# A change to a kernel

A Trainium2 kernel in raw Bass. Each change is traced through the code before it is run; then its result is given, and at the end why.

## The inputs

From the reference program:

~~~python
kernel_name = 'mk_gnn_preln_d2_gnn_r8_896af3'
_drawn_inputs = setup_inputs
def setup_inputs(seed: int=0):
    np.random.seed(seed)
    _w = jnp.asarray
    def _rec_inputs():
        import jax
        import jax.numpy as jnp
        _gk = jax.random.key(seed)
        x = -8.776e-05 + 1 * jax.random.normal(jax.random.fold_in(_gk, 1), (1250, 512), jnp.float32)
        _s = jax.random.randint(jax.random.fold_in(_gk, 2), (20000,), 0, 1250, jnp.int32)
        _d = jax.random.randint(jax.random.fold_in(_gk, 3), (20000,), 0, 1250, jnp.int32)
        _loop = jnp.arange(1250, dtype=jnp.int32)
        src = jnp.concatenate([_s, _d, _loop])
        dst = jnp.concatenate([_d, _s, _loop])
        _o = jnp.argsort(dst, stable=True)
        src = src[_o]
        dst = dst[_o]
        edge_weight = jax.random.uniform(jax.random.fold_in(_gk, 13), (41250,), jnp.float32, 0.0, 0.999998)
        return (x, src, dst, edge_weight)
    x, src, dst, edge_weight = _rec_inputs()
    def _L0_gnn_setup():
        import jax, jax.numpy as jnp
        import numpy as np
        N_NODES = 1250
        N_EDGES = 20000
        D_FEAT = 512
        OUT_CH = 512
        key = jax.random.key(seed)
        k1, k2, k3, k4 = jax.random.split(key, 4)
        x = jax.random.normal(k1, (N_NODES, D_FEAT), dtype=jnp.float32)
        edge_index = jax.random.randint(k2, (N_EDGES, 2), 0, N_NODES, dtype=jnp.int64)
        W = jax.random.normal(k3, (OUT_CH, 2 * D_FEAT), dtype=jnp.float32) / np.sqrt(2 * D_FEAT)
        b = jax.random.normal(k4, (OUT_CH,), dtype=jnp.float32) * 0.01
        return {'x': x, 'edge_index': edge_index, 'num_local_nodes': N_NODES, 'W': W, 'b': b}
    _L0_gnn_all = _L0_gnn_setup()
    _L0_gnn_in = {k: v for k, v in _L0_gnn_all.items() if k in ('W', 'b')}
    del _L0_gnn_all
    def _L1_gnn_setup():
        import jax, jax.numpy as jnp
        import numpy as np
        N_NODES = 12500
        N_EDGES = 50000
        IN_FT = 512
        OUT_FT = 512
        key = jax.random.key(seed)
        k_feat, k_ei, k_ew, k_w, k_a = jax.random.split(key, 5)
        feat = jax.random.normal(k_feat, (N_NODES, IN_FT), dtype=jnp.float32)
        edge_index = jax.random.randint(k_ei, (2, N_EDGES), 0, N_NODES, dtype=jnp.int64)
        edge_weight = jax.random.uniform(k_ew, (N_EDGES,), dtype=jnp.float32)
        bound = float(np.sqrt(6.0 / (IN_FT + OUT_FT)))
        W = jax.random.uniform(k_w, (OUT_FT, IN_FT), dtype=jnp.float32, minval=-bound, maxval=bound)
        alpha = jnp.array(0.25, dtype=jnp.float32)
        return {'feat': feat, 'edge_index': edge_index, 'edge_weight': edge_weight, 'num_nodes': N_NODES, 'W': W, 'alpha': alpha}
    _L1_gnn_all = _L1_gnn_setup()
    _L1_gnn_in = {k: v for k, v in _L1_gnn_all.items() if k in ('W', 'alpha')}
    del _L1_gnn_all
    return {'x': x, 'src': src, 'dst': dst, 'edge_weight': edge_weight, 'L0_gnn_W': _L0_gnn_in['W'], 'L0_gnn_b': _L0_gnn_in['b'], 'L1_gnn_W': _L1_gnn_in['W'], 'L1_gnn_alpha': _L1_gnn_in['alpha']}
def setup_inputs(seed=0):
    import zlib
    import numpy as np
    out = dict(_drawn_inputs(seed))
    spreads = {}
    factors = {'L0_gnn_b': 3.811}
    for name, (base, spread) in spreads.items():
        noise = np.random.default_rng([zlib.crc32(name.encode()), seed]).standard_normal(out[name].shape)
        drawn = base * np.exp(spread * noise) if base else spread * noise
        out[name] = jnp.asarray(drawn.astype(out[name].dtype))
    for name, factor in factors.items():
        out[name] = (out[name] * factor).astype(out[name].dtype)
    return out
~~~

## The kernel

This version passes the check below. Parts that the changes do not touch are left out, as marked.

~~~python
from contextlib import ExitStack
import concourse.bass as bass
from concourse import mybir
ALU = mybir.AluOpType
ACT = mybir.ActivationFunctionType
AX = mybir.AxisListType
F32 = mybir.dt.float32
F32R = mybir.dt.float32r
BF16 = mybir.dt.bfloat16
F16 = mybir.dt.float16
I32 = mybir.dt.int32
U16 = mybir.dt.uint16
# ... lines 13 to 17 left out
NBLK = N // BN
NBKT = NBLK * NBLK
EROWS = 125
ECOLS = E // EROWS
# ... lines 22 to 25 left out
NBP = NBLK // 2
NMIX = NBLK * NBP
MGRP = -(-NMIX // GRP)
# ... lines 29 to 42 left out
CHUNK = 66
NCHUNK = ECOLS // CHUNK
PICK = 7
NPICK = -(-NBKT // PICK)
HCOLS = 11
KINDS = ["AADADADADAVDADAADADADAADADADVADAD" * 2] * (NCHUNK - 1) + ["DAADVADADAV" * 6]
PE_COLS = [(k, c) for k in range(NCHUNK) for c in range(CHUNK) if KINDS[k][c] != "D"]
DMA_COLS = [(k, c) for k in range(NCHUNK) for c in range(CHUNK) if KINDS[k][c] == "D"]
FIRST = [sum(at < k for at, _ in PE_COLS) for k in range(NCHUNK + 1)]
ACT_BEFORE = [sum(KINDS[k][c] == "A" for k, c in PE_COLS[:q]) for q in range(len(PE_COLS))]
DVE_BEFORE = [sum(KINDS[k][c] == "V" for k, c in PE_COLS[:q]) for q in range(len(PE_COLS))]
BATCH = 14
BATCHES_OF = [range(k * BATCH, len(DMA_COLS), 2 * BATCH) for k in range(2)]
SENT = [sum(min(BATCH, len(DMA_COLS) - n) for n in BATCHES_OF[k]) for k in range(2)]
# ... lines 57 to 63 stand in the diff
UNROLL = 4
TURNS = (NGRP - 4) // UNROLL
REST = 2 + TURNS * UNROLL
KC = D // P
# ... lines 68 to 71 left out
IN_RANGE = "the offsets come from counts of started blocks and buckets, 1 to 10 or 100 by construction"
assert EROWS * ECOLS == E and NCHUNK * CHUNK == ECOLS and ECOLS % HCOLS == 0 and CHUNK % 2 == 0
assert 2 * NCHUNK == NBLK and UNROLL % 2 == 0 and GRP % 2 == 0 and NT * TILE <= 2 * MID_SLOT < UPPER
def build(nc, x, src, dst, edge_weight, w0, b0, w1, alpha, out):
    rows_dram = nc.dram_tensor("edge_rows", [2, AGRP, GRP * P], BF16).ap()
    table_dram = nc.dram_tensor("edge_table", [1 + P * NT, TABLE_FIELDS], F32).ap()
    with ExitStack() as top:
        def sb(name, shape, dt, scope=top, side="left"):
            return scope.enter_context(nc.sbuf_tensor(name, shape, dt, side=side))
        def sem(name):
            return top.enter_context(nc.semaphore(name))
        S = sb("S", [P, NBLK, D], F32)
        ident = sb("ident", [P, P], F32)
# ... lines 85 to 105 left out
        with ExitStack() as early:
            w_in = sb("w_in", [P, KC, 2 * D], F32, early, "right")
            zeros = sb("zeros", [P, NT, TABLE_FIELDS], F32, early, "right")
            def early_sb(name, shape, dt):
                return sb(name, shape, dt, early, "right")
            ones = early_sb("ones", [P, P], F32)
            before = early_sb("before", [P, P], F32)
            same_col = early_sb("same_col", [HCOLS * NBLK, HCOLS], F32)
            same_blk = early_sb("same_blk", [HCOLS * NBLK, NBLK], F32)
            masked = early_sb("masked", [HCOLS * NBLK, NBLK, HCOLS], F32)
            by_col = early_sb("by_col", [HCOLS * NBLK, NBLK], F32)
            spread_sum = early_sb("spread_sum", [HCOLS * NBLK, NBLK, NBLK], F32)
            zt = early_sb("zt", [EROWS, NBKT], F32)
            tiles_of = early_sb("tiles_of", [EROWS, NBKT], F32)
            tiles_to = early_sb("tiles_to", [EROWS, NBKT], F32)
# ... lines 121 to 132 stand in the diff
        scope_ab = ExitStack()
        a_hi = sb("a_hi", [BN, NBLK * D], F32R, scope_ab, "right")
        a_lo = sb("a_lo", [BN, NBLK * D], F32R, scope_ab, "right")
        b_hi = sb("b_hi", [BN, NBLK * D], F32R, scope_ab, "right")
        b_lo = sb("b_lo", [BN, NBLK * D], F32R, scope_ab, "right")
        with ExitStack() as scope:
            def sb1(name, shape, dt, where=scope):
                return sb(name, shape, dt, where)
# ... lines 141 to 153 left out
            with ExitStack() as ranks:
                hot = sb1("hot", [EROWS + 3, NBKT, CHUNK], BF16, ranks)
            with ExitStack() as back:
# ... lines 157 to 159 left out
                started = sb1("started", [NBKT, PURE], F32, back)
                odd = sb1("odd", [P, MIXC], F32, back)
                spare_d = sb1("spare_d", [P, NT], F32, back)
            hot_room = sb1("hot_room", [P, NBKT * CHUNK], BF16)
            weight_all = raw[:, :, W_AT]
            iota = sb1("iota", [P, NT + 1], F32)
# ... lines 166 to 176 stand in the diff
            row_no = sb1("row_no", [EROWS, ECOLS], I32)
            mix_no = sb1("mix_no", [EROWS, ECOLS], F32)
            in_mix = sb1("in_mix", [EROWS, CHUNK], BF16)
            bkt_small = sb1("bkt_small", [NBKT, 8], F32)
            w0T = [sb1(f"w0T_{part}", [P, 2 * KC, D], F32R) for part in ("hi", "lo")]
# ... lines 182 to 184 left out
            h1T = [sb1(f"h1T_{part}", [P, KC, BN + 1], F32R) for part in ("hi", "lo")]
# ... lines 186 to 190 left out
            total_ps = psum[0:EROWS, 1, 0:NBKT]
            base_col_ps = psum[0:NBKT, 1, 128:129]
            HALF = CHUNK // 2
            def count_ps(k):
                return [psum[0:NBLK, bank, 0:HALF * NBLK] for bank in ((0, 2) if k == 1 else (4, 5))]
# ... lines 196 to 200 left out
            x_in = [sem(f"x_in{part}") for part in range(2)]
            w_loaded = sem("w_loaded")
            small_in = sem("small_in")
            consts = sem("consts")
# ... lines 205 to 221 left out
            started_ready = sem("started_ready")
            tables_ps = sem("tables_ps")
            counted = sem("counted")
# ... lines 225 to 231 stand in the diff
            slot_bases = sem("slot_bases")
            rows_in = sem("rows_in")
            hot_made = sem("hot_made")
            prefixed = sem("prefixed")
            planes_clear = sem("planes_clear")
            picked = sem("picked")
# ... lines 238 to 263 left out
            with nc.Block() as block:
                @block.sync
                def _(sp):
                    for rows in SPLIT:
                        sp.dma_start(src_i[rows], src.rearrange("(p c) -> p c", p=EROWS)[rows]).then_inc(src_in, 16)
                    for part, blocks in enumerate(X_PARTS):
                        for rows in SPLIT:
                            sp.dma_start(S[rows, blocks], x.rearrange("(b p) d -> p b d", p=BN)[rows, blocks]).then_inc(x_in[part], 16)
                        if part == 0:
                            sp.dma_start(w_in[:], w0.rearrange("(o p) i -> p o i", p=P)).then_inc(w_loaded, 16)
                    sp.dma_start(bias_row[:], b0.rearrange("(a d) -> a d", a=1)).then_inc(small_in, 16)
                    sp.dma_start(alpha_t[:], alpha.rearrange("(a d) -> a d", a=1).to_broadcast([P, 1])).then_inc(small_in, 16)
# ... lines 276 to 290 stand in the diff
                    sp.dma_start(raw.rearrange("p t f -> p (t f)"),
                                 table_dram[1:1 + P * NT].rearrange("(p t) f -> p (t f)", p=P)).then_inc(table_in, 16)
                    sp.wait_ge(table_in, 16)
                    sp.wait_ge(small_in, 32)
                @block.gpsimd
                def _(pool):
                    steps = [0]
                    def own(ins):
                        steps[0] += 1
                        ins.then_inc(pool_own, 1)
                        pool.wait_ge(pool_own, steps[0])
                    pool.iota(iota[:], [[1, NT + 1]], base=0, channel_multiplier=0,
                              allow_small_or_imprecise_dtypes=True).then_inc(consts, 1)
                    own(pool.memset(ones[:], 1.0))
                    pool.affine_select(out=ident[:], in_=ones[:], compare_op=ALU.is_equal, fill=0.0, base=0,
                                       pattern=[[-1, P]], channel_multiplier=1).then_inc(consts, 1)
                    own(pool.affine_select(out=before[:], in_=ones[:], compare_op=ALU.is_gt, fill=0.0, base=0,
                                           pattern=[[1, P]], channel_multiplier=-1))
# ... lines 309 to 316 stand in the diff
                              allow_small_or_imprecise_dtypes=True).then_inc(consts, 1)
                    pool.tensor_copy(ones_r[:], ones[0:2, :]).then_inc(ones_row_r, 1)
                    own(pool.memset(all_one, 1.0))
                    own(pool.tensor_scalar(t1, n_bkt, -(NBLK - 1) / 2, 1.0 / NBLK, ALU.add, ALU.mult))
                    own(pool.tensor_scalar(t2, t1, MAGIC, None, ALU.add))
                    own(pool.tensor_scalar(t3, t2, -MAGIC, -float(NBLK), ALU.add, ALU.mult))
                    own(pool.tensor_tensor(t1, n_bkt, t3, ALU.add))
                    own(pool.tensor_scalar(t2, t1, -1.0, 1.0, ALU.mult, ALU.add))
                    own(pool.tensor_scalar(src_start, t2, 0.0, None, ALU.max))
                    pool.tensor_scalar(dst_coef, src_start, -float(NBLK), 1.0, ALU.mult, ALU.add).then_inc(table_coef, 1)
# ... lines 327 to 330 left out
                    pool.tensor_tensor(fields[:, :, CODE_AT + 2], weight[:], fields[:, :, CODE_AT + 1],
                                       ALU.subtract).then_inc(fields_ready, 1)
                    pool.wait_ge(small_in, 32)
                    own(pool.tensor_copy(bias_part[0][:], bias_row[:]))
                    own(pool.tensor_tensor(bias_part[1][:], bias_row[:], bias_part[0][:].bitcast(F32), ALU.subtract))
# ... lines 336 to 339 left out
                    for n, (k, at) in enumerate(DMA_COLS):
                        c = k * CHUNK + at
# ... lines 342 to 351 left out
                    pool.tensor_tensor(weight_l[:], weight_all, weight_h[:].bitcast(F32), ALU.subtract)
                @block.vector
                def _(dve):
                    steps = [0]
                    def own(ins):
                        steps[0] += 1
                        ins.then_inc(vstep, 1)
                        dve.wait_ge(vstep, steps[0])
                    def hot_of_block(k, s):
                        cols = slice(k * CHUNK, (k + 1) * CHUNK)
                        dve.tensor_tensor(hot[0:EROWS, s * NBLK:(s + 1) * NBLK, :], dig_d[:, :, cols],
# ... lines 363 to 391 stand in the diff
                        cols = slice(k * CHUNK, (k + 1) * CHUNK)
# ... lines 393 to 399 stand in the diff
                        own(dve.tensor_scalar(quotient, slot[:], -(TILE - 1) / 2, 1.0 / TILE, ALU.add, ALU.mult))
                        own(dve.tensor_scalar(whole, quotient, MAGIC, -MAGIC, ALU.add, ALU.add))
                        own(dve.tensor_tensor(after, whole, upper, ALU.subtract))
                        dve.scalar_tensor_tensor(out=at, in0=whole, scalar=-float(TILE), in1=slot[:], op0=ALU.mult, op1=ALU.add)
                        dve.tensor_scalar(in_mix[:], after, float(MID_TILE), None, ALU.is_equal)
                        own(dve.scalar_tensor_tensor(out=tile, in0=after, scalar=float(MID_TILE), in1=whole, op0=ALU.is_le, op1=ALU.add))
                        own(dve.copy_predicated(tile, in_mix[:].bitcast(U16), mix_no[:, cols]))
                        dve.scalar_tensor_tensor(out=row_no[:, cols], in0=at, scalar=float(NT), in1=tile, op0=ALU.mult,
                                                 op1=ALU.add).then_inc(slots_ready, 1)
                    def column(q):
                        k, at = PE_COLS[q]
                        r = q % RING
                        c = k * CHUNK + at
# ... lines 413 to 418 left out
                        else:
                            shape = [EROWS, PIECES, TILE]
                            dve.scalar_tensor_tensor(out=lane_piece[r][:], in0=iota[0:EROWS, 0:TILE].unsqueeze(1).to_broadcast(shape),
                                                     scalar=lane[:, k % 2, at:at + 1],
                                                     in1=fields[:, c, PIECE_AT:PIECE_AT + PIECES].unsqueeze(2).to_broadcast(shape),
                                                     op0=ALU.is_equal, op1=ALU.mult).then_inc(dve_pieces, 1)
                    def low_of_h(b):
                        dve.wait_ge(hT_hi, b + 1)
                        dve.tensor_tensor(h1T[1][:, :, 0:BN], turn_ps, h1T[0][:, :, 0:BN].bitcast(F32),
                                          ALU.subtract).then_inc(hT_lo, 1)
# ... lines 429 to 434 left out
                    own(dve.tensor_scalar(blk_a[:], node_f[:], -(BN - 1) / 2, 1.0 / BN, ALU.add, ALU.mult))
# ... lines 436 to 440 left out
                    dve.wait_ge(consts, 2)
                    by = ident[0:HCOLS * NBLK, 0:HCOLS * NBLK].rearrange("p (s c) -> p s c", s=NBLK)
                    dve.tensor_reduce(same_col[:], by.rearrange("p s c -> p c s"), AX.X, ALU.add).then_inc(dconst, 1)
                    dve.tensor_reduce(same_blk[:], by, AX.X, ALU.add).then_inc(dconst, 1)
# ... lines 445 to 448 left out
                    own(dve.tensor_scalar(pair_of, blk[:, 1, :], -0.5, 0.5, ALU.add, ALU.mult))
                    own(dve.tensor_scalar(pair_of, pair_of, MAGIC, 1.0 - MAGIC, ALU.add, ALU.add))
                    dve.scalar_tensor_tensor(out=mix_no[:], in0=blk[:, 0, :], scalar=float(NBP), in1=pair_of, op0=ALU.mult, op1=ALU.add)
# ... lines 452 to 454 left out
                    own(dve.tensor_tensor(masked[:], hist_ps.rearrange("p (d c) -> p d c", d=NBLK),
                                          same_col[:].unsqueeze(1).to_broadcast(shape), ALU.mult))
                    own(dve.tensor_reduce(by_col[:], masked[:], AX.X, ALU.add))
                    shape = [HCOLS * NBLK, NBLK, NBLK]
                    dve.tensor_tensor(spread_sum[:], same_blk[:].unsqueeze(2).to_broadcast(shape),
                                      by_col[:].unsqueeze(1).to_broadcast(shape), ALU.mult).then_inc(spread_done, 1)
                    hot_of_block(0, 5)
                    dve.tensor_copy(iota_h[:], iota[:, 0:P])
                    dve.memset(planes[:], 0.0).then_inc(planes_clear, 1)
                    dve.wait_ge(totals, 1)
                    by_pair = [t.rearrange("p (q k) -> p q k", k=2) for t in (total_ps, zt, tiles_of, tile_base, slot_base)]
                    total_p, zt_p, tiles_p, base_p, slot_p = by_pair
                    dve.tensor_scalar(zt_p[:, :, 0], total_p[:, :, 0], -(TILE - 1) / 2, 1.0 / TILE, ALU.add, ALU.mult)
                    own(dve.tensor_reduce(both[:], total_p, AX.X, ALU.add))
                    own(dve.tensor_scalar(zt_p[:, :, 1], both[:], (TILE - 1) / 2 - TILE, 1.0 / TILE, ALU.add, ALU.mult))
                    own(dve.tensor_scalar(tiles_of[:], zt[:], MAGIC, -MAGIC, ALU.add, ALU.add))
                    own(dve.tensor_tensor(zt_p[:, :, 1], tiles_p[:, :, 1], tiles_p[:, :, 0], ALU.subtract))
                    own(dve.tensor_scalar(tiles_p[:, :, 1], zt_p[:, :, 1], 0.0, None, ALU.max))
                    in_blk, pair_a, pair_b, pair_to, start = (blk_small[:, k, :] for k in range(5))
                    own(dve.tensor_reduce(in_blk, tiles_of.rearrange("p (s d) -> p s d", s=NBLK), AX.X, ALU.add))
                    own(dve.tensor_scalar(pair_a, in_blk, (PAIR - 1) / 2, 1.0 / PAIR, ALU.add, ALU.mult))
                    own(dve.tensor_scalar(pair_a, pair_a, MAGIC, -MAGIC, ALU.add, ALU.add))
                    own(dve.tensor_tensor_scan(pair_to, ones_row[:, 0:NBLK], pair_a, float(MIXC // PAIR), ALU.mult, ALU.add))
                    own(dve.tensor_tensor(pair_b, pair_to, pair_a, ALU.subtract))
                    own(dve.tensor_tensor_scan(tiles_to[:], ones_row[:], tiles_of[:], 0.0, ALU.mult, ALU.add))
                    own(dve.tensor_tensor(zt[:], tiles_to[:], tiles_of[:], ALU.subtract))
                    first_of_blk = zt.rearrange("p (s d) -> p s d", s=NBLK)[:, :, 0]
                    own(dve.scalar_tensor_tensor(out=start, in0=pair_b, scalar=float(PAIR), in1=first_of_blk,
                                                 op0=ALU.mult, op1=ALU.subtract))
                    by_blk = tile_base.rearrange("p (s d) -> p s d", s=NBLK)
                    dve.tensor_tensor(by_blk, zt.rearrange("p (s d) -> p s d", s=NBLK),
                                      start.unsqueeze(2).to_broadcast([EROWS, NBLK, NBLK]), ALU.add).then_inc(base_ready, 1)
                    dve.wait_ge(base_ready, 1)
                    dve.tensor_scalar(slot_p[:, :, 0], base_p[:, :, 0], float(TILE), None, ALU.mult)
# ... lines 489 to 501 stand in the diff
                    upper_bits = local[:, 0, :]
                    own(dve.scalar_tensor_tensor(out=upper_bits, in0=node_f[:, 0, :], scalar=float(TILE), in1=node_f[:, 1, :],
                                                 op0=ALU.mult, op1=ALU.add))
                    own(dve.scalar_tensor_tensor(out=upper_bits, in0=blk[:, 0, :], scalar=-float(BN * TILE), in1=upper_bits,
                                                 op0=ALU.mult, op1=ALU.add))
                    own(dve.scalar_tensor_tensor(out=upper_bits, in0=blk[:, 1, :], scalar=-(UPPER / 2 + BN), in1=upper_bits,
                                                 op0=ALU.mult, op1=ALU.add))
                    own(dve.scalar_tensor_tensor(out=upper_bits, in0=pair_of, scalar=UPPER, in1=upper_bits,
                                                 op0=ALU.mult, op1=ALU.add))
                    dve.tensor_scalar(fields[:].bitcast(I32)[:, :, CODE_AT], upper_bits, float(SHIFT_S * TILE + 1) - UPPER,
                                      65536.0, ALU.add, ALU.mult).then_inc(code_ready, 1)
# ... lines 513 to 520 left out
                    for k in range(NCHUNK):
                        for i in range(FIRST[k + 1] - FIRST[k]):
                            q = FIRST[k] + i
                            column(q)
                            if k == 0 and i == 1:
# ... lines 526 to 528 left out
                                dve.tensor_tensor(shift[0:BN, :], neg_mean[0:BN, :], rstd[0:BN, :], ALU.mult).then_inc(rstd_ready, 1)
                            b, stage = divmod(q - REST_AT, STEP)
                            if stage == 0 and 0 <= b < NBLK:
                                low_of_h(b)
                            if k + 1 < NCHUNK:
# ... lines 534 to 544 stand in the diff
                                    dve.wait_ge(slots_ready, k + 2)
                            elif i == 0:
                                dve.wait_ge(base_out, 1)
                                dve.tensor_scalar(started[:], iota[0:NBKT, MIXC:NT], col_base, None, ALU.is_ge).then_inc(started_ready, 1)
# ... lines 549 to 552 left out
                    dve.tensor_scalar(odd[:], code[:, 0:MIXC], 0.0, -2.0, ALU.is_lt, ALU.mult)
# ... lines 554 to 559 left out
                    own(dve.scalar_tensor_tensor(out=local_d[:, 0:MIXC], in0=odd[:], scalar=1.0, in1=local_d[:, 0:MIXC],
                                                 op0=ALU.add, op1=ALU.mult))
                    dve.tensor_scalar(local_o[:], local_d[:, 0:MIXC], -1.0, None, ALU.mult)
                @block.tensor
                def _(pe):
                    def count(k, cols):
                        for c in cols:
                            if c == 0 and k > 1:
                                pe.wait_ge(picked, k * NPICK)
                            at = k * CHUNK + c
                            mm = pe.matmul(count_ps(k)[c // HALF][:, (c % HALF) * NBLK:(c % HALF + 1) * NBLK],
                                           dig_s[:, :, at], dig_d[:, :, at], start=True, stop=True)
                        if CHUNK - 1 in cols:
                            mm.then_inc(counted, 1)
                    def prefix(k, g):
                        n = k * NPICK + g
                        nb = min(PICK, NBKT - g * PICK)
                        if g == 0:
                            pe.wait_ge(hot_made, (k + 1) * NBLK)
                            pe.wait_ge(rows_in, 32 * (k + 1))
                            pe.wait_ge(upper_in, 16)
                        if n >= 3:
                            pe.wait_ge(picked, n - 2)
                        pe.matmul(psum[0:EROWS, 3 + n % 3, 0:nb * CHUNK], before_b[0:EROWS + 3, 0:EROWS],
                                  hot[:, g * PICK:g * PICK + nb, :].rearrange("p b c -> p (b c)"),
# ... lines 585 to 612 left out
                    def turn_h(b):
# ... lines 614 to 616 left out
                        for c in range(KC):
                            mm = pe.transpose(turn_ps[:, c, :], h1[:, c * P:(c + 1) * P], ident[0:BN, 0:BN])
# ... lines 619 to 641 left out
                    pe.wait_ge(digits_ready, 2 * NBLK)
                    pe.wait_ge(grouped, 1)
                    for g in range(ECOLS // HCOLS):
                        cols = slice(g * HCOLS, (g + 1) * HCOLS)
# ... lines 646 to 655 stand in the diff
                    weights(0)
                    pe.wait_ge(slot_bases, 1)
                    pe.matmul(base_col_ps, tile_base[0:1, :], ones[0:1, 0:1], start=True, stop=True).then_inc(base_col, 1)
                    weights(1)
# ... lines 660 to 664 left out
                    pe.wait_ge(count_out, 2)
                    for k in range(NCHUNK):
                        last = FIRST[k + 1] - FIRST[k] - 1
                        for i in range(last + 1):
# ... lines 669 to 679 left out
                            part = i - last + COUNT_BACK
                            if k + 2 < NCHUNK and 0 <= part < 3:
                                count(k + 2, range(CHUNK // 3 * part, CHUNK // 3 * (part + 1)))
                            if k + 1 < NCHUNK:
                                if PREFIX_AT <= i < PREFIX_AT + NPICK:
                                    prefix(k + 1, i - PREFIX_AT)
                            elif i == 6:
# ... lines 687 to 690 left out
                                pe.matmul(psum[0:1, 5, 0:PURE // PAIR], src_start, started[:, 0:PURE:PAIR],
                                          start=True, stop=True).then_inc(tables_ps, 1)
                @block.scalar
                def _(act):
# ... lines 695 to 708 stand in the diff
                        if KINDS[k][at] != "A":
                            return
                        r = q % RING
                        c = k * CHUNK + at
                        act.wait_ge(col_hot, ACT_BEFORE[q] + 1)
                        for f in range(PIECES):
                            ins = act.activation(lane_piece[r][:, f, :], hot_lane[r][:], ACT.Copy,
                                                 scale=fields[:, c, PIECE_AT + f:PIECE_AT + f + 1])
                        ins.then_inc(act_pieces, 1)
# ... lines 718 to 720 left out
                    def out_of_psum(b, m, part, done):
                        act.copy((a_hi, b_hi, a_lo, b_lo)[2 * part + m][:, b * D:(b + 1) * D],
# ... lines 723 to 726 left out
                    act.wait_ge(consts, 3)
                    act.copy(ident_b[:], ident[:])
                    act.copy(before_b[:], before[:]).then_inc(act_own, 1)
                    act.mul(minus_ident[:], ident[:], -1.0).then_inc(act_own, 1)
                    for v in range(NBLK):
                        act.wait_ge(digits_ready, v + 1)
                        ins = act.copy(by_group[:, :, v, :], dig_s[:, v, :].rearrange("p (g c) -> p g c", c=HCOLS))
                    ins.then_inc(grouped, 1)
                    steps = [2]
                    def step(ins):
                        steps[0] += 1
                        ins.then_inc(act_own, 1)
                        act.wait_ge(act_own, steps[0])
                    def moments(blocks):
                        for b in blocks:
                            step(act.activation(h1[:], S[0:BN, b, :], ACT.Identity, accum_out=sums[:, 0, b:b + 1]))
                        these = slice(blocks[0], blocks[-1] + 1)
                        step(act.mul(neg_mean[0:BN, these], sums[:, 0, these], -1.0 / D))
                        for b in blocks:
                            step(act.activation(h1[:], S[0:BN, b, :], ACT.Square, bias=neg_mean[0:BN, b:b + 1],
                                                accum_out=sums[:, 1, b:b + 1]))
                    def turned_weights(pair):
                        for i in (2 * pair, 2 * pair + 1):
                            act.wait_ge(w_ps, i + 1)
                            act.copy(w0T[0][:, i, :], psum[:, 6 + i % 2, :]).then_inc(w_hi, 1)
                        for i in (2 * pair, 2 * pair + 1):
                            act.wait_ge(w_low, i + 1)
                            act.copy(w0T[1][:, i, :], psum[:, 6 + i % 2, :]).then_inc(w_lo, 1)
                    act.wait_ge(act_own, 2)
                    act.wait_ge(x_in[0], 32)
# ... lines 757 to 765 stand in the diff
                    act.wait_ge(x_in[1], 32)
                    moments(range(2, NBLK))
                    act.wait_ge(dconst, 1)
# ... lines 769 to 773 left out
                    for k in range(NCHUNK):
                        for i in range(FIRST[k + 1] - FIRST[k]):
                            q = FIRST[k] + i
                            pieces(q)
                            if k + 2 < NCHUNK and i == FIRST[k + 1] - FIRST[k] - 1 - COPY_BACK:
                                copy_counts(k + 2)
                            for b in range(NBLK):
# ... lines 781 to 785 left out
                                if stage == ROUND_AT:
                                    act.wait_ge(h_ps, b + 1)
                                    act.copy(h1T[0][:, :, 0:BN], turn_ps).then_inc(hT_hi, 1)
# ... lines 789 to 795 left out
                            if k == NCHUNK - 1 and i == 9:
                                act.wait_ge(tables_ps, 1)
                                act.activation(expand_at[:, :, 0:GRP], psum[0:1, 3, 0:PURE].rearrange("p (g j) -> p g j", j=GRP),
                                               ACT.Copy, bias=float((NBLK - 1) * D), scale=float(D))
                                act.activation(gather_at[:, :, 0:GRP], psum[0:1, 4, 0:PURE].rearrange("p (g j) -> p g j", j=GRP),
                                               ACT.Copy, bias=-float(BN), scale=float(BN))
                                for table in (expand_at, gather_at):
                                    act.activation(table[:, :, GRP:GRP + 2],
                                                   psum[0:1, 5, 0:PURE // PAIR].rearrange("p (g h) -> p g h", h=2),
                                                   ACT.Copy, bias=-float(D), scale=float(D))
        scope_m, scope = ExitStack(), ExitStack()
        M = sb("M", [BN, NBKT, BN], F32, scope_m)
# ... lines 808 to 893 left out
        with nc.Block() as block:
            @block.sync
            def _(sp):
                for f, row in enumerate((row_d, row_s)):
                    sp.wait_ge(rows_out, f + 1)
                    sp.dma_start(rows_dram[f], row[:]).then_inc(rows_stored[f], 16)
                for g in range(1, AGRP):
                    for f in range(2):
                        k = (g - 1) % SPREADS * 2 + f
                        if g == 1:
                            sp.wait_ge(rows_stored[f], 16)
                        if g == 2 and f == 0:
                            sp.wait_ge(first_spread, 2)
                        if g > SPREADS:
                            had = g - SPREADS
                            sp.wait_ge(squared, squares_before(had) + (f + 1 if had < NGRP else 3 - f))
                        at = row_of(g)
                        sp.dma_start(spread[k][:], rows_dram[f, at:at + 1, :].to_broadcast([BN, GRP * P])).then_inc(spread_in[k], 16)
                sp.wait_ge(edge_ready, PURE + NMIX)
                sp.dma_start(w1_in[:], w1.rearrange("(o p) i -> p o i", p=P)).then_inc(w1_loaded, 16)
                for b in range(NBLK):
                    sp.wait_ge(out_ready, b + 1)
                    for rows in SPLIT:
                        sp.dma_start(out[b * BN:(b + 1) * BN, :][rows], result[b % 2][rows]).then_inc(stored[b % 2], 16)
                for k in range(2):
                    sp.wait_ge(stored[k], 32 * (NBLK // 2))
            @block.gpsimd
            def _(pool):
# ... lines 922 to 927 left out
                def weigh(g, k, h, first=False):
# ... lines 929 to 932 left out
                    for f, part in enumerate((weight_h[:].bitcast(F32), weight_l)):
                        pool.tensor_tensor(hot_w[h][:, :, f, :], hot_d[k][:, 0, h * PAIR:(h + 1) * PAIR, :],
                                           part[:, bass.ds(g * GRP + (MIXC + h * PAIR), PAIR)].unsqueeze(2)
                                           .to_broadcast([P, PAIR, OHW]), ALU.mult).then_inc(hots_w, 1)
                def add_weights(g, h, first=False):
                    at = offsets(g, h)
                    pool.wait_ge(m_joined, g * 2 + h + 1)
                    for j in range(PAIR):
# ... lines 941 to 944 left out
                        part = M.rearrange("p b n -> p (b n)")[:, bass.ds(at[j], BN)]
                        pool.tensor_tensor(part, part, pair_w[h][:, j, 0, 0:BN], ALU.add).then_inc(m_added, 1)
# ... lines 947 to 959 left out
                def weigh_mixed(m):
# ... lines 961 to 968 left out
                    for f, part in enumerate((weight_h[:].bitcast(F32), weight_l)):
                        pool.tensor_tensor(hot_w[h][:, f], hot_d[(NGRP + u) % 2][:, :, j, :],
                                           part[:, m:m + 1].unsqueeze(2).to_broadcast([P, 2, OHW]), ALU.mult).then_inc(mix_weighed, 1)
# ... lines 972 to 977 left out
            def _(pe):
# ... lines 979 to 1068 left out
                def sum_mixed(m):
# ... lines 1070 to 1074 left out
                    pe.matmul(node_ps[s % 2][:], hot_s[k][:, j, 0:BN], msg_lo[j][:], start=False,
                              stop=p == NBP - 1).then_inc(tile_summed, 1)
# ... lines 1077 to 1125 left out
                for b in range(NBLK):
# ... lines 1127 to 1129 left out
                    if b < 2:
                        pe.wait_ge(mix_added, NMIX - 1 + b)
# ... lines 1132 to 1150 left out
            def _(act):
# ... lines 1152 to 1157 left out
                def one_hot_of(n, hot):
                    act.wait_ge(squared, n)
                    act.activation(hot[:], square[:], ACT.Relu, bias=1.0, scale=-1.0).then_inc(turned, 1)
                def copy_weights(g, h, first=False):
# ... lines 1162 to 1164 left out
                    act.copy(pair_w[h][:], m_ps[h][:]).then_inc(m_copied, 1)
# ... lines 1166 to 1209 left out
                for f, row in enumerate((row_d, row_s)):
                    act.wait_ge(rows_ps, f + 1)
                    act.copy(row[:], edge_ps[f][0:AGRP, :]).then_inc(rows_out, 1)
# ... lines 1213 to 1231 left out
                def high_of_m(d):
                    act.copy(M_d[d % 2][0][:, :, 0:BN], blocks_of_m(d)).then_inc(m_hi, 1)
# ... lines 1234 to 1237 left out
                def high_of_w1(i):
                    act.wait_ge(w1_ps, i + 1)
                    act.copy(w1T[0][:, i, :], psum[:, i, :]).then_inc(w1_hi, 1)
# ... lines 1241 to 1253 left out
                for b in range(NBLK):
# ... lines 1255 to 1263 left out
                    if b >= 1:
                        act.wait_ge(g_ps, b)
                        act.copy(G[0][:, b - 1, :], psum[0:BN, 6 + (b - 1) % 2, :]).then_inc(g_hi, 1)
                act.wait_ge(mix_added, NMIX)
                high_of_m(0)
                act.wait_ge(g_ps, NBLK)
                act.copy(G[0][:, NBLK - 1, :], psum[0:BN, 6 + (NBLK - 1) % 2, :]).then_inc(g_hi, 1)
# ... lines 1271 to 1275 left out
            def _(dve):
# ... lines 1277 to 1297 left out
                def group(g, k, start=None, last=False):
                    for j in range(GRP):
                        dve.wait_ge(hi_ready, g * GRP + j + 1)
                        dve.scalar_tensor_tensor(out=msg_lo[j][:], in0=edge_ps[j][:], scalar=0.0,
                                                 in1=msg_hi[j][:].bitcast(F32), op0=ALU.max,
                                                 op1=ALU.subtract).then_inc(lo_ready, 1)
# ... lines 1304 to 1337 left out
                def rest(b):
# ... lines 1339 to 1342 left out
                    dve.scalar_tensor_tensor(out=shift[0:BN, lo:hi], in0=mv[:, lo:hi, 0], scalar=-1.0,
                                             in1=rstd[0:BN, lo:hi], op0=ALU.mult, op1=ALU.mult).then_inc(rstd3, 1)
                def low_of(out, value, high, done):
                    dve.tensor_tensor(out, value, high.bitcast(F32), ALU.subtract).then_inc(done, 1)
# ... lines 1347 to 1366 left out
                def add_block(s):
                    dve.wait_ge(tile_summed, PURE + (s + 1) * NBP)
# ... lines 1369 to 1373 left out
                def mixed(u):
                    for m in tiles_of_mix(u):
                        j = m % GRP
                        dve.wait_ge(hi_ready, PURE + m + 1)
                        dve.scalar_tensor_tensor(out=msg_lo[j][:], in0=edge_ps[j][:], scalar=0.0,
                                                 in1=msg_hi[j][:].bitcast(F32), op0=ALU.max,
                                                 op1=ALU.subtract).then_inc(lo_ready, 1)
# ... lines 1381 to 1442 left out
                for b in range(NBLK):
# ... lines 1444 to 1452 left out
                    dve.tensor_scalar(neg_part[:], o, 0.0, alpha_t[0:BN, :], ALU.min, ALU.mult).then_inc(out_step, 1)
# ... lines 1454 to 1476 left out
~~~

## The check

Each version is built for the chip and then run in the instruction-level simulator with its race detector on. The run must end, and the outputs must be finite and agree with the reference within bounds. A version can fail by a data race, a semaphore race, a deadlock, NaN or inf, wrong values, a read of memory that it has not written, or a refusal by the build. The simulator fills memory that was never written with NaN and refuses most reads of bytes that still belong to an earlier tile.

## Change 1, to the kernel above

~~~diff
--- before.py
+++ after.py
@@ -57,7 +57,7 @@
 SPLIT = (slice(0, 112), slice(112, BN))
 X_PARTS = (slice(0, 2), slice(2, NBLK))
 BASES_AT, PREFIX_AT, PICK_AT, SLOTS_AT = 4, 9, 14, 30
-COUNT_BACK, COPY_BACK = 7, 1
+COUNT_BACK, COPY_BACK = 7, 3
 STEP = 16
 NORMAL_AT, TURN_AT, ROUND_AT, REST_AT, PRODUCT_AT = 2, 5, 8, 12, 13
 HI_AT, LOW_AT, LO_AT = (19, 23), (23, 26), (27, 29)
@@ -121,12 +121,11 @@
             tile_base = early_sb("tile_base", [EROWS, NBKT], F32)
             slot_base = early_sb("slot_base", [EROWS, NBKT], F32)
             both = early_sb("both", [EROWS, NMIX], F32)
-            own_mix = early_sb("own_mix", [NBLK, NBLK, NBP], F32)
-            mix_at = early_sb("mix_at", [NBLK, NBP], F32)
-            base_up = early_sb("base_up", [NBLK, NBLK, CHUNK], BF16)
+            own_mix = early_sb("own_mix", [NBKT, NBP * NBLK, 2], F32)
+            base_up = early_sb("base_up", [NBKT, CHUNK], BF16)
             blk_small = early_sb("blk_small", [EROWS, 6, NBLK], F32)
             ones_row = early_sb("ones_row", [EROWS, NBKT], F32)
-            own_base = early_sb("own_base", [NBLK, NBLK, NBLK], F32)
+            own_base = early_sb("own_base", [NBKT, NBKT], F32)
             bias_row = early_sb("bias_row", [1, D], F32)
             bias_part = [sb(f"bias_{part}", [1, D], F32R, early, "right") for part in ("hi", "lo")]
             by_group = early_sb("by_group", [EROWS, ECOLS // HCOLS, NBLK, HCOLS], BF16)
@@ -166,11 +165,14 @@
             minus_ident = sb1("minus_ident", [P, P], F32R)
             ones_r = sb1("ones_r", [2, P], F32R)
             before_b = sb1("before_b", [P, P], BF16)
-            keep = sb1("keep", [NBLK, NBLK, CHUNK + 1], BF16)
-            counts = sb1("counts", [NBLK, NBLK, CHUNK + 1], F32)
-            base_hi = sb1("base_hi", [NBLK, NBLK, CHUNK], BF16)
-            base_lo = sb1("base_lo", [NBLK, NBLK, CHUNK], BF16)
-            planes = sb1("planes", [EROWS, PICK, CHUNK], F32)
+            keep = sb1("keep", [NBKT, CHUNK + 1], BF16)
+            counts_out = sb1("counts_out", [NBLK, NBLK, CHUNK], BF16)
+            counts = sb1("counts", [NBKT, CHUNK + 1], BF16)
+            running = [sb1(f"running{k}", [NBKT, CHUNK + 1], F32) for k in range(2)]
+            base_hi = sb1("base_hi", [NBKT, CHUNK], BF16)
+            base_lo = sb1("base_lo", [NBKT, CHUNK], BF16)
+            bases_at = sb1("bases_at", [NBKT, 2], F32)
+            planes = sb1("planes", [EROWS, 2 * PICK, CHUNK], F32)
             slot = sb1("slot", [EROWS, CHUNK], F32)
             tile_no = sb1("tile_no", [EROWS, 2, CHUNK], F32)
             lane = sb1("lane", [EROWS, 2, CHUNK], F32)
@@ -225,7 +227,7 @@
             count_out = sem("count_out")
             scan_step = sem("scan_step")
             base_rows = sem("base_rows")
-            carried = sem("carried")
+            counts_in = sem("counts_in")
             upper_row = sem("upper_row")
             mix_bases = sem("mix_bases")
             upper_in = sem("upper_in")
@@ -276,15 +278,21 @@
                     sp.wait_ge(cleared, 1)
                     sp.dma_start(table_dram[1:1 + P * NT].rearrange("(p t) f -> p (t f)", p=P),
                                  zeros.rearrange("p t f -> p (t f)")).then_inc(cleared_dram, 16)
+                    def counts_by_bucket(k):
+                        sp.wait_ge(count_out, k + 1)
+                        if k > 0:
+                            sp.wait_ge(scan_step, k)
+                        sp.dma_start(counts[:, 1:CHUNK + 1], counts_out[:]).then_inc(counts_in, 16)
+                    counts_by_bucket(0)
                     for k in range(NCHUNK):
                         for r, part in enumerate((base_hi, base_lo)):
                             sp.wait_ge(base_rows, 2 * k + r + 1)
-                            sp.dma_start(hot[EROWS + r:EROWS + r + 1].rearrange("p (s d) c -> p s (d c)", s=NBLK),
-                                         part.rearrange("s d c -> s (d c)")).then_inc(rows_in, 16)
+                            sp.dma_start(hot[EROWS + r:EROWS + r + 1], part[:]).then_inc(rows_in, 16)
                         if k == 0:
                             sp.wait_ge(upper_row, 1)
-                            sp.dma_start(hot[EROWS + 2:EROWS + 3].rearrange("p (s d) c -> p s (d c)", s=NBLK),
-                                         base_up.rearrange("s d c -> s (d c)")).then_inc(upper_in, 16)
+                            sp.dma_start(hot[EROWS + 2:EROWS + 3], base_up[:]).then_inc(upper_in, 16)
+                        if k + 1 < NCHUNK:
+                            counts_by_bucket(k + 1)
                     for k in range(2):
                         sp.wait_ge(scattered[k], 16 * SENT[k])
                     sp.wait_ge(slots_ready, NCHUNK)
@@ -309,8 +317,8 @@
                     pool.affine_select(out=before[:], in_=before[:], compare_op=ALU.is_gt, fill=1.0, base=EROWS,
                                        pattern=[[0, P]], channel_multiplier=-1).then_inc(consts, 1)
                     pool.memset(zeros[:], 0.0).then_inc(cleared, 1)
-                    own(pool.memset(keep[:], 1.0))
-                    pool.memset(keep[:, :, 0], 0.0).then_inc(consts, 1)
+                    pool.memset(counts[:, 0:1], 0.0)
+                    pool.memset(keep[:], 1.0).then_inc(consts, 1)
                     own(pool.iota(n_bkt, [[0, 1]], base=0, channel_multiplier=1,
                                   allow_small_or_imprecise_dtypes=True))
                     pool.iota(minus_no[:], [[0, 1]], base=-1, channel_multiplier=-1,
@@ -363,29 +371,30 @@
                                           dig_s[:, s, cols].unsqueeze(1).to_broadcast([EROWS, NBLK, CHUNK]),
                                           ALU.mult).then_inc(hot_made, 1)
                     def bases(k):
-                        dve.wait_ge(count_out, k + 1)
+                        dve.wait_ge(counts_in, 16 * (k + 1))
+                        start = bases_at[:, 0:1] if k == 0 else running[(k - 1) % 2][:, CHUNK:CHUNK + 1]
                         if k > 0:
-                            dve.wait_ge(carried, k)
-                        dve.tensor_tensor_scan(counts.rearrange("s d c -> s (d c)"), keep.rearrange("s d c -> s (d c)"),
-                                               counts.rearrange("s d c -> s (d c)"), 0.0, ALU.mult,
+                            dve.wait_ge(scan_step, k)
+                        dve.tensor_tensor_scan(running[k % 2][:], keep[:], counts[:], start, ALU.mult,
                                                ALU.add).then_inc(scan_step, 1)
                         if k > 0:
                             dve.wait_ge(rows_in, 32 * k)
                         dve.wait_ge(scan_step, k + 1)
-                        dve.tensor_copy(base_hi[:], counts[:, :, 0:CHUNK]).then_inc(base_rows, 1)
+                        dve.tensor_copy(base_hi[:], running[k % 2][:, 0:CHUNK]).then_inc(base_rows, 1)
                         dve.wait_ge(base_rows, 2 * k + 1)
-                        dve.tensor_tensor(base_lo[:], counts[:, :, 0:CHUNK], base_hi[:], ALU.subtract).then_inc(base_rows, 1)
-                        dve.wait_ge(base_rows, 2 * k + 2)
-                        dve.tensor_copy(counts[:, :, 0], counts[:, :, CHUNK]).then_inc(carried, 1)
+                        dve.tensor_tensor(base_lo[:], running[k % 2][:, 0:CHUNK], base_hi[:], ALU.subtract).then_inc(base_rows, 1)
                     def pick(k, g):
                         n = k * NPICK + g
                         nb = min(PICK, NBKT - g * PICK)
                         dve.wait_ge(prefixed, n + 1)
-                        if g > 0:
+                        half = PICK * (g % 2) if k == 0 else 0
+                        if g == 0:
+                            dve.wait_ge(planes_clear, k + 1)
+                        elif k == 0:
+                            dve.wait_ge(picked, n - 1)
+                        else:
                             dve.wait_ge(picked, n)
-                        else:
-                            dve.wait_ge(planes_clear, k + 1)
-                        dve.copy_predicated(planes[:, 0:nb, :].rearrange("p b c -> p (b c)"),
+                        dve.copy_predicated(planes[:, half:half + nb, :].rearrange("p b c -> p (b c)"),
                                             hot[0:EROWS, g * PICK:g * PICK + nb, :].rearrange("p b c -> p (b c)").bitcast(U16),
                                             psum[0:EROWS, 3 + n % 3, 0:nb * CHUNK]).then_inc(picked, 1)
                     def slots(k):
@@ -393,7 +402,8 @@
                         quotient, upper, whole, after = (planes[:, i, :] for i in range(4))
                         tile, at = tile_no[:, k % 2, :], lane[:, k % 2, :]
                         dve.wait_ge(picked, (k + 1) * NPICK)
-                        own(dve.tensor_reduce(slot[:], planes.rearrange("p b c -> p c b"), AX.X, ALU.add))
+                        used = planes[:, 0:2 * PICK if k == 0 else PICK, :]
+                        own(dve.tensor_reduce(slot[:], used.rearrange("p b c -> p c b"), AX.X, ALU.add))
                         own(dve.tensor_scalar(quotient, slot[:], -MID_SLOT, 1.0 / UPPER, ALU.add, ALU.mult))
                         own(dve.tensor_scalar(upper, quotient, MAGIC, -MAGIC, ALU.add, ALU.add))
                         own(dve.scalar_tensor_tensor(out=slot[:], in0=upper, scalar=-UPPER, in1=slot[:], op0=ALU.mult, op1=ALU.add))
@@ -489,13 +499,13 @@
                     dve.scalar_tensor_tensor(out=slot_p[:, :, 1], in0=base_p[:, :, 0], scalar=float(TILE),
                                              in1=total_p[:, :, 0], op0=ALU.mult, op1=ALU.add).then_inc(slot_bases, 1)
                     dve.wait_ge(slot_bases, 1)
-                    own(dve.tensor_tensor(own_base[:], slot_base.rearrange("p (s d) -> p s d", s=NBLK)[0:NBLK],
-                                          ident[0:NBLK, 0:NBLK].unsqueeze(2).to_broadcast([NBLK, NBLK, NBLK]), ALU.mult))
-                    own(dve.tensor_reduce(counts[:, :, 0], own_base.rearrange("p s d -> p d s"), AX.X, ALU.add))
-                    own(dve.tensor_tensor(own_mix[:], base_p.rearrange("p (s q) k -> p s q k", s=NBLK)[0:NBLK, :, :, 1],
-                                          ident[0:NBLK, 0:NBLK].unsqueeze(2).to_broadcast([NBLK, NBLK, NBP]), ALU.mult))
-                    dve.tensor_reduce(mix_at[:], own_mix.rearrange("p s q -> p q s"), AX.X, ALU.add).then_inc(mix_bases, 1)
+                    dve.scalar_tensor_tensor(out=own_base[:], in0=slot_base[0:NBKT, :], scalar=1.0, in1=ident[0:NBKT, 0:NBKT],
+                                             op0=ALU.mult, op1=ALU.mult, accum_out=bases_at[:, 0:1]).then_inc(mix_bases, 1)
+                    dve.scalar_tensor_tensor(out=own_mix[:], in0=base_p[0:NBKT, :, 1:2].to_broadcast([NBKT, NMIX, 2]), scalar=1.0,
+                                             in1=ident[0:NBKT, 0:NBKT].rearrange("p (q k) -> p q k", k=2),
+                                             op0=ALU.mult, op1=ALU.mult, accum_out=bases_at[:, 1:2]).then_inc(mix_bases, 1)
                     dve.wait_ge(consts, 5)
+                    dve.wait_ge(mix_bases, 1)
                     bases(0)
                     for s in range(6, NBLK):
                         hot_of_block(0, s)
@@ -534,11 +544,11 @@
                                 if i < NBLK:
                                     hot_of_block(k + 1, i)
                                 if i == NBLK:
-                                    dve.memset(planes[:], 0.0).then_inc(planes_clear, 1)
+                                    dve.memset(planes[:, 0:PICK, :], 0.0).then_inc(planes_clear, 1)
                                 if i == BASES_AT:
                                     bases(k + 1)
                                 for g in range(NPICK):
-                                    if i == PICK_AT + g // 2 * 2:
+                                    if i == PICK_AT + g:
                                         pick(k + 1, g)
                                 if i == SLOTS_AT:
                                     slots(k + 1)
@@ -646,10 +656,10 @@
                         mm = pe.matmul(hist_ps, by_group[:, g].rearrange("p s c -> p (s c)"), dig_d[:, :, cols],
                                        start=(g == 0), stop=(g == ECOLS // HCOLS - 1))
                     mm.then_inc(hist_done, 1)
+                    count(0, range(CHUNK))
                     pe.wait_ge(spread_done, 1)
                     pe.matmul(total_ps, ones[0:HCOLS * NBLK, 0:EROWS], spread_sum.rearrange("p s d -> p (s d)"),
                               start=True, stop=True).then_inc(totals, 1)
-                    count(0, range(CHUNK))
                     count(1, range(CHUNK))
                     pe.wait_ge(w_loaded, 16)
                     pe.wait_ge(act_own, 2)
@@ -695,14 +705,14 @@
                     def copy_counts(k):
                         act.wait_ge(counted, k + 1)
                         if k > 0:
-                            act.wait_ge(carried, k)
+                            act.wait_ge(counts_in, 16 * k)
                         if k == 1:
                             for h in range(2):
-                                ins = act.copy(counts[:, :, 1 + h * HALF:1 + (h + 1) * HALF],
+                                ins = act.copy(counts_out[:, :, h * HALF:(h + 1) * HALF],
                                                count_ps(k)[h].rearrange("s (c d) -> s d c", d=NBLK))
                             ins.then_inc(count_out, 1)
                             return
-                        act.copy(counts[:, :, 1:CHUNK + 1].rearrange("s d (h c) -> s d h c", h=2),
+                        act.copy(counts_out.rearrange("s d (h c) -> s d h c", h=2),
                                  psum[0:NBLK, 4:6, 0:HALF * NBLK].rearrange("s h (c d) -> s d h c", d=NBLK)).then_inc(count_out, 1)
                     def pieces(q):
                         k, at = PE_COLS[q]
@@ -757,9 +767,8 @@
                     moments(range(2))
                     copy_counts(0)
                     turned_weights(0)
-                    act.wait_ge(mix_bases, 1)
-                    act.activation(base_up.rearrange("s (q k) c -> s q (k c)", k=2),
-                                   mix_at[:].unsqueeze(2).to_broadcast([NBLK, NBP, 2 * CHUNK]), ACT.Copy,
+                    act.wait_ge(mix_bases, 2)
+                    act.activation(base_up[:], bases_at[:, 1:2].to_broadcast([NBKT, CHUNK]), ACT.Copy,
                                    bias=-float(MID_TILE) * UPPER, scale=UPPER).then_inc(upper_row, 1)
                     turned_weights(1)
                     copy_counts(1)
~~~

### Trace

1. The hunks in order.
   - COPY_BACK goes from 1 to 3.
   - `own_mix`, `base_up` and `own_base` become one row per bucket; `mix_at` is dropped.
   - `keep`, `base_hi`, `base_lo` and `counts` become [100, …]; `counts_out`, `running[2]` and `bases_at` are new; `planes` doubles to 14 slots.
   - Semaphore `carried` goes, `counts_in` comes.
   - SP gains `counts_by_bucket`; the row DMAs to `hot` take whole parts.
   - Pool clears `counts[:, 0:1]` and sets `keep` to 1.
   - DVE: `bases`, `pick` and `slots` change; the bases come from two `accum_out` instructions; the memset of `planes` in the loop covers 7 slots; picks move to PICK_AT + g.
   - PE: `count(0)` moves before the wait on `spread_done`.
   - ACT: `copy_counts` writes `counts_out`; `upper_row` waits for `mix_bases` 2.

2. Space. Per partition on the left, keep loses 1206 B, counts 2546 B, and the two base parts 2376 B. Added are counts_out 1320, running 536, bases_at 8 and planes 1848. The sum falls. In `early`, base_up loses 1188 B and own_mix gains 200 B. Nothing grows.

3. Arithmetic of the scan. Column 0 of `counts` is 0 and `keep` is 1, so out[0] = start, and out[66] = start plus 66 counts. The next chunk starts at `running[(k - 1) % 2][:, CHUNK:CHUNK + 1]`, the value that `carried` used to copy. Is bf16 enough for a count? One column has 125 edges, so a count is at most 125, exact in 8 bits. The scan output stays F32. The pointer scalar, the inputs and the output all start at partition 0.

4. Start values. `slot_base` and `tile_base` derive from `total_ps`, a matmul with all ones, so all 125 rows are equal. Row b times the identity, summed, gives slot_base[b]. For own_mix, bucket b is (q, j) = (b // 2, b % 2) and picks base_p[:, q, 1], the shared tile of the pair, as `mix_at` did. Shapes are [100,50,2] three times. That the `accum_out` of `scalar_tensor_tensor` adds is not printed; one nonzero element per row makes a sum the needed reading. The activation for `base_up` keeps its bias and scale.

5. Ordering of bases_at. Both instructions increment `mix_bases` on DVE. DVE waits for 1 before the scan reads column 0, while the second instruction writes column 1, disjoint bytes. ACT waits for 2 before reading column 1. Closed.

6. The Pool memset of `counts[:, 0:1]` carries no increment. `keep` follows on the same queue and increments `consts`, and minus_no brings it to 5. The Trainium skill says that each Q7 core takes its share in FIFO order and that completion needs all eight cores. DVE's `dve.wait_ge(consts, 5)` therefore covers it. The DMA writes columns 1 to 66 only.

7. The relay. ACT copies count k, count_out = k+1; SP waits for it and for scan_step k, then sends; counts_in reaches 16(k+1); DVE scans. Can ACT overwrite `counts_out` while a DMA reads it? `act.wait_ge(counts_in, 16 * k)` waits for DMA k-1 in full. Can a DMA overwrite `counts` under scan k-1? scan_step k closes that. Two DMAs never share counts_in in flight, since DMA k+1 follows base_rows 2k+2, which follows DVE's wait for 16(k+1).

8. `running`. Scan 2 writes running[0], last read by base_lo of chunk 0. DMA 2 is issued after base_rows 4, so the wait for counts_in 48 orders it. `base_hi` is rewritten only after rows_in 32k. Both hold.

9. Does the relay deadlock at the start? SP: cleared, count_out 1 (ACT after x_in[0], sent earlier), send 0. DVE: base_rows 1 and 2. SP: rows, then upper_row. ACT reaches upper_row after turned_weights(0), which needs PE's weights(0), after count(1). Then copy_counts(1) waits for counts_in 16, already due. SP sends 1 after count_out 2 and scan_step 1. PE's low parts of the weights stand in lines left out; bases(0) needs nothing from ACT past copy_counts(0), so DVE is not held by it. No cycle shows.

10. Main loop, chunk k. DVE at i=4 waits for counts_in 16(k+2), for which count_out k+2 comes from the previous chunk. ACT at last-3 needs counted k+3; PE finishes the third part at last-5 and needs pieces only up to there. COPY_BACK 3 is safe. For chunk 3 no further count or copy arises (k+2 = 5), and SP skips the send after k = 4.

11. PSUM banks 4 and 5. count(k+2) waits for `picked` (k+2)*15, so all prefixes there are read. prefix(k+2) waits for rows_in, which chains back through base_rows, counts_in and count_out to ACT's copy. Ordered.

12. The moved count(0) writes banks 4 and 5 with no wait on spread_done, while DVE may still read `hist_ps`. The bank of hist_ps is in lines left out. count(1), which takes banks 0 and 2, remains after spread_done, and total_ps is in bank 1. On printed lines there is no clash.

13. Picks. Chunk 0: g=0 waits for planes_clear 1 and takes half 0; g=1 takes half 7 to 13 and waits for picked 0; g=2 waits for picked 1, which is pick 0, the last user of half 0; g=14 (nb=2) waits for picked 13, pick 12. The first memset clears all 14, and slots(0) reduces 14. For k≥1 half is 0, the wait is for picked n, and 7 planes are cleared and reduced. Each edge lies in one bucket, so the sum has one nonzero term. Planes 7 to 13 are stale later but not read.

14. Pick position. pick g was at 14 + even floor, now at 14+g, last at 28, before slots at 30. PE's prefix g at 9+g waits for pick g-3, at DVE column 11+g, two columns ahead. Even picks had that same distance of two before, so the ring demand is not greater, and low_of_h waits on PE work (TURN_AT 5) several columns earlier.

15. DMA shapes. counts [100,66] from counts_out [10,10,66] has equal flat order, s*10+d, and 6600 elements. Does the build accept unequal shapes? The passing code sent [10,660] into [1,10,660], which differs only by a unit dim; this one regroups. The Trainium skill requires the partition in dim 0 of each side, which holds on both: 10 partitions out, 100 in. It describes k as a divisor of both dim sizes, so the sides may differ on the chip. The builder's own check is not printed. The `hot` rows [1,100,66] from [100,66] differ by a unit dim as before.

16. `early` and scope_ab share the right side, so shrinking base_up shifts later early buffers by about 1 KB against a_*. base_up's reader is the DMA counted by upper_in, which PE awaits in prefix(0). The waits before the first write of a_* are left out.

17. Weighing. No printed line yields a fault. The riskiest access is the repartitioning DMA, held by `sp.wait_ge(scan_step, k)` and `act.wait_ge(counts_in, 16 * k)`. The remaining doubts are the builder's shape check and the bank of hist_ps. The forecast is a pass.

Verdict before the run: it passes the check (chance of passing: 80 in 100).

### Result

The version failed with a data race.

~~~text
RaceCondition: Single-core race (core 0)
WRITE(counts) without proper synchronization with prior op WRITE(counts) which is Pool instruction #12, but this WRITE is only synchronized with Pool instructions through #11. The current op is SDMA packets on HWDGE queue of SP (qSPDynamicHW) engines 0,1,2,3,4,5,6,7,8,9 (#10 on engine 0).
The two writes touch different bytes of one aligned 4-byte SBUF block, which the hardware read-modify-writes as a unit.
Prior Instruction I-117 :  PL Memset out=[dt.bfloat16@counts_set:[[67, 100], [1, 1]]] mode=Const constant=0 
Current Instruction I-64 :  SP DMACopy wait:S[count_out]>=1 out=[dt.bfloat16@counts_set+1:[[67, 100], [1, 1], [1, 66]]] in=[dt.bfloat16@counts_out_set:[[660, 10], [66, 10], [1, 66]]] queue=qSPDynamicHW mode=Copy oob_is_err=True cce_op=AluOpType.bypass single_packet=False ant_dge_precooked=False  update:S[counts_in]+=16
~~~

## Trying a fix

The message pairs Pool's memset of `counts[:, 0:1]` (#12) with SP's first DMA into columns 1 to 66. A row is 67 bf16 elements: the memset writes bytes 0 and 1, the DMA starts at byte 2, and both halves lie in one 4-byte block. Before that DMA, SP waits for `cleared` and `count_out`, and is synchronized only through Pool #11, likely the memset of `zeros`. The added clear comes just after it, so `cleared` does not cover it; `consts`, which does, is awaited by DVE, not SP. A repair can order the clear before the DMA. Placing it ahead of the memset of `zeros` lets SP's existing wait cover it, without another wait or semaphore. The DMAs into `hot` write whole 13200-byte rows and have no such edge.

~~~diff
--- before.py
+++ after.py
@@ -317,6 +317,6 @@
                     pool.affine_select(out=before[:], in_=before[:], compare_op=ALU.is_gt, fill=1.0, base=EROWS,
                                        pattern=[[0, P]], channel_multiplier=-1).then_inc(consts, 1)
+                    pool.memset(counts[:, 0:1], 0.0)
                     pool.memset(zeros[:], 0.0).then_inc(cleared, 1)
-                    pool.memset(counts[:, 0:1], 0.0)
                     pool.memset(keep[:], 1.0).then_inc(consts, 1)
                     own(pool.iota(n_bkt, [[0, 1]], base=0, channel_multiplier=1,
~~~

The increment of `cleared` now follows the clear on Pool's queue, and SP waits for it before every DMA into `counts`. DVE's wait for `consts` 5 still covers the clear. No count or space changes, so no new deadlock arises. Later DMAs stay behind `scan_step`. The remaining risks were hidden by the early stop: the bank of `hist_ps` under the moved `count(0)`, and the odd bf16 split of `counts_out`, which resembles the passing `by_group` copies of 11 elements. A pass is more likely. Chance of passing: 82 in 100.

The patched version passed the check.

The pass confirms that `cleared`, incremented behind the clear on Pool's queue, orders it before SP's first DMA into `counts`. The patch cures the fault and keeps the whole change. The DMA of `zeros` now waits for the clear too. That instruction #11 is the memset of `zeros` was marked as likely and was not tested alone, and the patched version was not run on a chip.

## Why change 1 failed

The deciding rule comes from the message: an aligned 4-byte SBUF block is read-modify-written as a unit, so an engine's write and a DMA's write to different bytes of it race when unordered. A wait in the reader comes too late to order the two writers. Before the change `counts` was F32, each element filled its own 4-byte word, and neither Pool nor a DMA wrote it.

On a chip, the Trainium skill's DMA page says that transfers below 512 B are read-modify-written, and the runs are 132 B. The memset would normally be long finished. Harm is possible but not run.

The trace in hindsight. Step 6 went wrong. It closed the memset with "DVE's `dve.wait_ge(consts, 5)` therefore covers it. The DMA writes columns 1 to 66 only." The first sentence covers only the DVE reader. The second took disjoint bytes to be enough and worked out no byte addresses for the new type, though the printed shape `[NBKT, CHUNK + 1], BF16` gives them. Step 9 even named SP's wait for `cleared`, whose increment stood one instruction before the memset in Pool's queue; the patched version only swaps those two. Step 6's remark on Pool's order does hold, and the patched version rests on it.

Step 2's "Nothing grows" is false for single buffers: its own figures show `own_mix` up 200 B and `planes` up 1848 B, although the total does fall on the left and in `early`. Step 17's "No printed line yields a fault" is false as well: the printed memset, DMA and BF16 shape make the fault, and the two waits it names order other accesses of the DMA, not the memset. Step 8 is wrong to say that running[0] is last read by base_lo of chunk 0: scan 1 reads its column 66 as its start value after that. The wait for `scan_step` k in `bases` orders scan 2 behind that read, so step 8's conclusion holds.

To carry over. When a buffer has elements narrower than 4 bytes and a DMA and an engine write neighbouring columns, work out the byte offsets and require either separate aligned 4-byte blocks or a wait between the two writers, not only before the reader.
